# A change to a kernel

A Trainium2 kernel in raw Bass. Each change is traced through the code before it is run; then its result is given, and at the end why.

## The inputs

From the reference program:

~~~python
kernel_name = 'mk_sandwich_d1_jaxref_r8_a1e629'
~~~

The reference program's inputs, by name, type and shape:

~~~text
L0_attn_x: float32 [4, 256, 256]
L0_attn_Wq: float32 [256, 256]
L0_attn_Wk: float32 [256, 256]
L0_attn_Wv: float32 [256, 256]
L0_attn_Wo: float32 [256, 256]
L0_ffn_ln1_w: float32 [256]
L0_ffn_ln2_w: float32 [256]
L0_ffn_Wq: float32 [256, 4096]
L0_ffn_Wk: float32 [256, 512]
L0_ffn_Wv: float32 [256, 512]
L0_ffn_Wo: float32 [4096, 256]
L0_ffn_Wr: float32 [256, 32]
L0_ffn_expert_bias: float32 [32]
L0_ffn_Wg: float32 [32, 256, 128]
L0_ffn_Wu: float32 [32, 256, 128]
L0_ffn_Wd: float32 [32, 128, 256]
L0_ffn_Wsg: float32 [256, 128]
L0_ffn_Wsu: float32 [256, 128]
L0_ffn_Wsd: float32 [128, 256]
~~~

## The kernel

This version passes the check below. Parts that the changes do not touch are left out, as marked.

~~~python
from contextlib import ExitStack
import numpy as np
import concourse.bass as bass
from concourse import mybir
F32 = mybir.dt.float32
F32R = mybir.dt.float32r
BF16 = mybir.dt.bfloat16
ALU = mybir.AluOpType
ACT = mybir.ActivationFunctionType
AX = mybir.AxisListType.X
PART = 128
NB, SEQ, D = 4, 256, 256
# ... lines 13 to 18 left out
HPI, PAIRS = 8, 4
# ... lines 20 to 92 left out
class Turn:
# ... lines 94 to 115 left out
    def scalar(self, act):
        nc = self.m.nc
        for b in range(NB):
            act.wait_ge(self.turned, b + 1)
            for c in range(NC):
                scale = 1.0 if self.weight is None else self.weight[:, c:c + 1]
# ... lines 122 to 124 left out
    def vector(self, dve, b):
        nc = self.m.nc
        dve.wait_ge(self.hi_done, b + 1)
        for c in range(NC):
            scale = 1.0 if self.weight is None else self.weight[:, c:c + 1]
# ... lines 130 to 150 left out
                at = part * NC * D
                return m.a_wo[:, at:at + NC * D].rearrange("p (c n) -> p c n", c=NC)
            at = part * 2 * NC * A_QKV
            half = m.a_wqkv[:, at:at + 2 * NC * A_QKV]
            return half.rearrange("p (g c n) -> p c g n", g=2, c=NC)[:, :, :, i * PART:(i + 1) * PART]
        @block.sync
        def _(sp):
            x = dram["x"].rearrange("b (t p) d -> p (b t) d", p=PART)
            for t in range(NT):
                sp.dma_start(m.x[:, t, :], x[:, t, :]).then_inc(x_loaded[t], 16)
            sp.dma_start(m.rope[:], dram["rope"]).then_inc(tables_loaded, 16)
            for i, name in enumerate(("ln1_w", "ln2_w")):
                sp.dma_start(m.lnw[:, i, :], dram[name].rearrange("(c p) -> p c", p=PART),
                             allow_slow_non_contiguous=True).then_inc(tables_loaded, 16)
            for dst, src in group_weights(m, dram, 0):
                sp.dma_start(dst, src).then_inc(tables_loaded, 16)
            sp.wait_ge(tables_loaded, 16 * (3 + W_DMAS))
        @block.gpsimd
        def _(pool):
            for buf in (m.ident, m.ident16, m.mask):
                nc.gpsimd.memset(buf[:], 0.0).then_inc(zeroed, 1)
            pool.wait_ge(zeroed, 3)
            for buf in (m.ident, m.ident16):
                nc.gpsimd.affine_select(out=buf[:], in_=buf[:], compare_op=ALU.not_equal, fill=1.0,
                                        base=0, pattern=[[-1, PART]],
                                        channel_multiplier=1).then_inc(const_ready, 1)
            nc.gpsimd.affine_select(out=m.mask[:], in_=m.mask[:], compare_op=ALU.is_ge, fill=NEG,
                                    base=0, pattern=[[-1, PART]],
                                    channel_multiplier=1).then_inc(const_ready, 1)
            nc.gpsimd.memset(m.b_w[:, 2 * B_W:4 * B_W].bitcast(F32), 0.0)
        @block.tensor
        def _(pe):
            pe.wait_ge(const_ready, 3)
            for i in range(4):
                pe.wait_ge(w_loaded, 64)
                wait(pe, w_lo, i - 1)
                for r in range(NC):
                    for c in range(NC):
                        last = nc.tensor.transpose(w_bank(i)[:, c, r * PART:(r + 1) * PART],
                                                   w_nat[:, i, r, c * PART:(c + 1) * PART], m.ident[:])
                last.then_inc(w_turned, 1)
            turn.tensor(pe)
        def w_views(i, part):
            src = w_bank(i)
            if i < 3:
                src = src.rearrange("p c (g n) -> p c g n", g=2)
            return w_slot(i, part), src
        w_scale = [float(A_DH) ** -0.5, 1.0, 1.0, 1.0]
        @block.scalar
        def _(act):
            for i, name in enumerate(("a_wq", "a_wk", "a_wv", "a_wo")):
                act.dma_start(w_nat[:, i, :, :], dram[name].rearrange("(r p) n -> p r n", p=PART),
                              ).then_inc(w_loaded, 16)
            norm.scalar(act)
            for i in range(4):
                act.wait_ge(w_turned, i + 1)
                dst, src = w_views(i, 0)
                nc.scalar.activation(dst, src, ACT.Copy, scale=w_scale[i]).then_inc(w_hi, 1)
            turn.scalar(act)
        @block.vector
        def _(dve):
            nc.vector.memset(m.acc[:], 0.0)
            norm.vector(dve, lambda t: m.x[:, t, :], lambda t: dve.wait_ge(x_loaded[t], 16))
            for t in range(NT):
                norm.apply(m.rows[:, t, :], m.x[:, t, :], t).then_inc(turn.rows_ready, 1)
            for i in range(4):
                dve.wait_ge(w_hi, i + 1)
                dst, src = w_views(i, 1)
                hi, _ = w_views(i, 0)
                for c in range(NC):
                    last = nc.vector.scalar_tensor_tensor(
                        out=dst[:, c], in0=src[:, c], scalar=w_scale[i], in1=hi[:, c].bitcast(F32),
                        op0=ALU.mult, op1=ALU.subtract)
                last.then_inc(w_lo, 1)
            for b in range(NB):
                turn.vector(dve, b)
# ... lines 227 to 232 stand in the diff
        m.tag = tag
        sb, sem = self.sb, self.sem
        self.src_t = sb("src_t", [PART, SLOT], F32R)
        self.qt = sb("qt", [PART, 2, 2, 2 * SEQ], F32R)
        self.prob = sb("prob", [PART, PAIRS, 2, PCOLS])
        self.prob_t = sb("prob_t", [PART, 2, 2, 2 * PCOLS], F32R)
        self.negmax = sb("negmax", [PART, 2, 2, NTT])
        self.sums = sb("sums", [PART, PAIRS, 2 * NTT])
        self.rsum = sb("rsum", [PART, PAIRS, 2 * NTT])
        self.src_loaded = sem("src_loaded")
        self.unit_full = sem("unit_full")
        self.unit_free = sem("unit_free")
        self.qt_full = sem("qt_full")
        self.qt_hi = sem("qt_hi")
        self.qt_ready = sem("qt_ready")
        self.s_full = sem("s_full")
        self.max_ready = sem("max_ready")
        self.exp_done = sem("exp_done")
        self.rsum_ready = sem("rsum_ready")
        self.prob_ready = sem("prob_ready")
        self.pt_full = sem("pt_full")
        self.pt_hi = sem("pt_hi")
        self.pt_ready = sem("pt_ready")
        self.pv_done = sem("pv_done")
        self.o_hi = sem("o_hi")
        self.o_ready = sem("o_ready")
        self.w_done = sem("w_done")
        self.y_added = sem("y_added")
        self.v_raw = sem("v_raw")
        self.v_hi = sem("v_hi")
        self.v_ready = sem("v_ready")
        self.kt_ready = sem("kt_ready")
    def sb(self, name, shape, dt=F32):
        return self.m.sb(name, shape, dt, ctx=self.ctx)
    def sem(self, name):
        return self.m.sem(name, ctx=self.ctx)
    COPIED = 3
    def src(self, it, part, c, t):
        at = part * NC * SEQ + c * SEQ + t * PART
        if isinstance(it, int) and it < self.COPIED:
            at += self.batch(it) * SLOT
            return self.m.act_t[:, at:at + PART]
        return self.src_t[:, at:at + PART]
    def wait_src(self, pe, it):
        if not (isinstance(it, int) and it < self.COPIED):
            pe.wait_ge(self.src_loaded, 16 * (it - self.COPIED + 1))
    def pe_scores(self, pe, it, p, P):
        nc, m = self.m.nc, self.m
        wait(pe, self.qt_ready, P + 1)
        self.pe_wait_keys(pe, it, p)
        for h in range(2):
            wait(pe, self.exp_done, 2 * P - 1 + h)
            for t in range(NTT):
                lo, width = t * PART, (t + 1) * PART
                out = m.s_ps[:, h, lo:lo + width]
                diagonal = m.s_ps[:, h, lo + width - PART:lo + width]
                self.pe_score(out, it, p, h, t, width)
                last = nc.tensor.matmul(diagonal, m.ident16[:], m.mask[:], start=False, stop=True)
            last.then_inc(self.s_full, 1)
    def pe_prob_t(self, pe, p, P):
        nc, m = self.m.nc, self.m
        wait(pe, self.prob_ready, P + 1)
        wait(pe, self.pt_ready, P)
        for h in range(2):
            for at, col in ((h * SEQ, 0), (h * SEQ + PART, PART), (2 * SEQ + h * PART, 2 * PART)):
                last = nc.tensor.transpose(m.pt_ps[:, at:at + PART],
                                           self.prob[:, p, h, col:col + PART], m.ident[:])
        last.then_inc(self.pt_full, 1)
    def stage(self, it, p, lag):
        P = PAIRS * it + p - lag
        if isinstance(P, int) and not 0 <= P < PAIRS * self.ITS:
            return None
        return it + (p - lag) // PAIRS, (p - lag) % PAIRS, P
    def early_unit(self, p, units):
        return self.schedule[p][0] if units and self.schedule[p] else None
    def late_unit(self, it, p, units):
        if p == 0:
            known = isinstance(it, int) and not 0 < it < self.ITS
            return None if known or len(self.schedule[-1]) < 2 else (it, self.schedule[-1][1])
        return (it + 1, self.schedule[p - 1][1]) if units and len(self.schedule[p - 1]) > 1 else None
# ... lines 313 to 331 stand in the diff
        for h in range(2):
            wait(act, self.max_ready, 2 * P + 1 + h)
            for t in range(NTT):
                lo, width = t * PART, (t + 1) * PART
                k = 2 * h + t
                last = nc.scalar.activation(self.prob[:, p, h, lo:lo + width],
                                            m.s_ps[:, h, lo:lo + width], ACT.Exp,
                                            bias=self.negmax[:, p % 2, t, h:h + 1],
                                            accum_out=self.sums[:, p, k:k + 1])
            last.then_inc(self.exp_done, 1)
    def act_prob_t(self, act, p, P):
        wait(act, self.pt_full, P + 1)
        wait(act, self.pv_done, P - 1)
        self.m.nc.scalar.activation(self.prob_t[:, p % 2, 0, :], self.m.pt_ps[:, 0:2 * PCOLS],
                                    ACT.Copy).then_inc(self.pt_hi, 1)
    def slot_act(self, act, it, p, units=True):
        if prob := self.stage(it, p, 3):
# ... lines 349 to 358 stand in the diff
        if u is not None:
            self.act_unit(act, it + 1, u)
        if now and p == PAIRS - 1:
            self.act_values(act, it)
        if now and p == PAIRS - 2:
            self.act_weights(act, it)
    def dve_max(self, dve, p, P):
        nc, m = self.m.nc, self.m
        wait(dve, self.exp_done, 2 * P - 2)
        for h in range(2):
            wait(dve, self.s_full, 2 * P + 1 + h)
            for t in range(NTT):
                lo, width = t * PART, (t + 1) * PART
                last = nc.vector.tensor_reduce(self.negmax[:, p % 2, t, h:h + 1],
                                               m.s_ps[:, h, lo:lo + width], AX, ALU.max, negate=True)
            last.then_inc(self.max_ready, 1)
    def dve_normalise(self, dve, p, P):
        nc = self.m.nc
        wait(dve, self.exp_done, 2 * P + 2)
        nc.vector.reciprocal(self.rsum[:, p, :], self.sums[:, p, :]).then_inc(self.rsum_ready, 1)
        if self.POOL_NORMALISES:
            return
        wait(dve, self.rsum_ready, P + 1)
        for h in range(2):
            for t in range(NTT):
                lo, width = t * PART, (t + 1) * PART
                k = 2 * h + t
                row = self.prob[:, p, h, lo:lo + width]
                last = nc.vector.tensor_scalar(row, row, self.rsum[:, p, k:k + 1], None, ALU.mult)
        last.then_inc(self.prob_ready, 1)
    def pool_normalise(self, pool, p, P):
        wait(pool, self.rsum_ready, P + 1)
        rsum = self.rsum[:, p, :].rearrange("p (h t) -> p h t", h=2)
        for t in range(NTT):
            lo, width = t * PART, (t + 1) * PART
            rows = self.prob[:, p, :, lo:lo + width]
            last = self.m.nc.gpsimd.tensor_tensor(
                rows, rows, rsum[:, :, t:t + 1].to_broadcast([PART, 2, width]), ALU.mult)
        last.then_inc(self.prob_ready, 1)
    def dve_prob_t(self, dve, p, P):
        wait(dve, self.pt_hi, P + 1)
        self.m.nc.vector.tensor_tensor(self.prob_t[:, p % 2, 1, :], self.m.pt_ps[:, 0:2 * PCOLS],
                                       self.prob_t[:, p % 2, 0, :].bitcast(F32),
                                       ALU.subtract).then_inc(self.pt_ready, 1)
    def dve_add(self, dve, it):
        into = self.m.acc[:, bass.ds(self.batch(it) * (NTT * D), NTT * D)]
        wait(dve, self.w_done, self.projected(it))
        wait(dve, self.y_added, it)
        self.m.nc.vector.tensor_tensor(into, self.m.y_ps[:], into, ALU.add).then_inc(self.y_added, 1)
    def slot_dve(self, dve, it, p, units=True):
        if now := self.stage(it, p, 0):
# ... lines 410 to 419 stand in the diff
            self.dve_outputs(dve, *out)
        u = self.early_unit(p, units)
        if u is not None:
            self.dve_unit(dve, it + 1, u)
        if now and p == PAIRS - 1:
            self.dve_values(dve, it)
        if p == 0 and not (isinstance(it, int) and it < 2):
            self.dve_add(dve, it - 2)
    def run(self, eng, slot, middles):
        for it in range(2):
            for p in range(PAIRS):
                slot(eng, it, p)
        for first, last in middles:
            self.splitting = last <= self.ITS - NB
            with eng.Fori(first, last) as it:
                for p in range(PAIRS):
                    slot(eng, it, p)
        for p in range(PAIRS):
            slot(eng, self.ITS - 1, p, units=False)
        for P in range(PAIRS * self.ITS, PAIRS * self.ITS + self.DRAIN):
# ... lines 440 to 445 stand in the diff
        super().__init__(m, ctx, "a_")
        sb, sem = self.sb, self.sem
        rest = m.b_w[:, 2 * B_W:4 * B_W]
        def place(n, pattern, **sizes):
            nonlocal rest
            rest, taken = rest[:, n:], rest[:, 0:n]
            return taken.rearrange(pattern, **sizes)
        self.v = place(2 * NTT * HPI * PART, "p (a t h n) -> p a t h n", a=2, t=NTT, h=HPI)
        self.q_stack = place(NTT * HPI * PART, "p (t n) -> p t n", t=NTT)
        self.k_stack = place(NTT * HPI * STACK, "p (t n) -> p t n", t=NTT)
        self.kt = place(2 * PAIRS * SEQ, "p n -> p n")
        self.v_row = sb("v_row", [PART, 2 * NTT * HPI * A_DH])
        self.ot = sb("ot", [PART, 2, SEQ], F32R)
        self.w_raw_hi = sem("w_raw_hi")
        self.stack_hi = sem("stack_hi")
        self.stack_ready = sem("stack_ready")
    def slot_pool(self, pool, it, p, units=True):
        if before := self.stage(it, p, 1):
            self.pool_normalise(pool, *before[1:])
    @staticmethod
    def batch(it):
        return it // 2
    @staticmethod
    def projected(it):
        return it + 1
    def weights(self, part, c, group):
        at = part * 2 * NC * A_QKV + c * A_QKV
        return self.m.a_wqkv[:, bass.ds(group * (NC * A_QKV) + at, A_QKV)]
    def pe_unit(self, pe, it, u):
        nc, m = self.m.nc, self.m
        n = self.UNITS * it + u
        if u < NTT:
            self.wait_src(pe, it)
            wait(pe, self.unit_free, n)
            for c in range(NC):
                last = three(nc, m.pj_ps[:, 0:A_QKV], self.src(it, 0, c, u), self.src(it, 1, c, u),
                             self.weights(0, c, it % 2), self.weights(1, c, it % 2),
                             c == 0, c == NC - 1)
        else:
            wait(pe, self.stack_ready, NTT * (it + 1))
            wait(pe, self.unit_free, n)
            for q in range(2):
                pair = 2 * (u - NTT) + q
                for t in range(NTT):
                    at = q * SEQ + t * PART
                    last = nc.tensor.transpose(
                        m.pj_ps[:, at:at + PART],
                        self.k_stack[:, t, pair * PART:(pair + 1) * PART].bitcast(F32), m.ident[:])
        last.then_inc(self.unit_full, 1)
    def pe_queries_t(self, pe, it, p, P):
        nc, m = self.m.nc, self.m
        wait(pe, self.stack_ready, NTT * (it + 1))
        wait(pe, self.qt_ready, P)
        for h in range(2):
            at = (2 * p + h) * PART - (STACK if h else 0)
            for t in range(NTT):
                last = nc.tensor.transpose(m.qt_ps[:, h * SEQ + t * PART:h * SEQ + (t + 1) * PART],
                                           self.q_stack[:, t, at:at + PART].bitcast(F32), m.ident[:])
        last.then_inc(self.qt_full, 1)
    def pe_wait_keys(self, pe, it, p):
        if p % 2 == 0:
            wait(pe, self.kt_ready, 2 * it + p // 2 + 1)
    def keys(self, it, p, n):
        return self.kt[:, bass.ds((it % 2) * (PAIRS * SEQ) + p * SEQ, n)]
    def pe_score(self, out, it, p, h, t, width):
        at = h * SEQ + t * PART
        self.m.nc.tensor.matmul(out, self.qt[:, p % 2, 0, at:at + PART], self.keys(it, p, width),
                                start=True, stop=False)
    def pe_values(self, pe, it, p, P):
        nc, m = self.m.nc, self.m
        wait(pe, self.pt_ready, P + 1)
        if p == 0:
            wait(pe, self.v_ready, it + 1)
            wait(pe, self.o_ready, it)
        par = p % 2
        for h in range(2):
            head = 2 * p + h
# ... lines 523 to 530 left out
    def pe_project(self, pe, it, p, P):
        if p != PAIRS - 1:
# ... lines 533 to 542 left out
    def act_outputs(self, act, it, p, P):
        if p != PAIRS - 1:
# ... lines 545 to 549 left out
    def dve_outputs(self, dve, it, p, P):
        if p != PAIRS - 1:
# ... lines 552 to 563 left out
    def act_values(self, act, it):
        nc = self.m.nc
        wait(act, self.v_raw, NTT * (it + 1))
        wait(act, self.pv_done, PAIRS * it)
# ... lines 568 to 579 left out
    def act_queries(self, act, it, p, P):
        wait(act, self.qt_full, P + 1)
        wait(act, self.s_full, 2 * P - 2)
        self.m.nc.scalar.activation(self.qt[:, p % 2, 0, :], self.m.qt_ps[:],
                                    ACT.Copy).then_inc(self.qt_ready, 1)
# ... lines 585 to 595 left out
    def act_unit(self, act, it, u):
# ... lines 597 to 599 left out
        if u < NTT:
            wait(act, self.qt_full, PAIRS * it)
# ... lines 602 to 607 left out
        else:
            wait(act, self.s_full, 2 * PAIRS * (it - 1))
            nc.scalar.activation(self.keys(it, 2 * (u - NTT), 2 * SEQ), m.pj_ps[:],
                                 ACT.Copy).then_inc(self.kt_ready, 1)
            act.wait_ge(self.kt_ready, 2 * it + u - NTT + 1)
            act.sem_inc(self.unit_free, 1)
    def dve_unit(self, dve, it, u):
        if u >= NTT:
            return
        nc = self.m.nc
        wait(dve, self.stack_hi, NTT * it + u + 1)
        q, k, v, qs, ks = self.stack_views(u)
        nc.vector.tensor_tensor(qs[:, :, 2, :], q, qs[:, :, 0, :].bitcast(F32), ALU.subtract)
        nc.vector.tensor_tensor(ks[:, :, 1, :], k, ks[:, :, 0, :].bitcast(F32),
                                ALU.subtract).then_inc(self.stack_ready, 1)
        wait(dve, self.v_ready, it - 1)
        nc.vector.tensor_copy(self.values(it, u), v).then_inc(self.v_raw, 1)
        dve.wait_ge(self.v_raw, NTT * it + u + 1)
        dve.sem_inc(self.unit_free, 1)
    def build(self, dram):
        nc, m = self.m.nc, self.m
        middles = ((2, self.ITS - 1),)
        block = self.ctx.enter_context(nc.Block())
        @block.sync
        def _(sp):
            def load(it, b):
                if not isinstance(it, int):
                    sp.wait_ge(self.unit_full, self.UNITS * (it - 1) + NTT)
                sp.dma_start(self.src_t[:].bitcast(F32), self.m.act_t[:, bass.ds(b * SLOT, SLOT)].bitcast(F32),
                             ).then_inc(self.src_loaded, 16)
            load(self.COPIED, 1)
            with sp.Fori(2, NB) as b:
                load(2 * b, b)
                load(2 * b + 1, b)
            sp.wait_ge(self.src_loaded, 16 * (self.ITS - self.COPIED))
        @block.gpsimd
        def _(pool):
            for q in range(4):
                pool.wait_ge(self.w_raw_hi, q + 1)
                at = slice(q * WQUART, (q + 1) * WQUART)
                nc.gpsimd.tensor_tensor(m.b_w[:, B_W:2 * B_W][:, at], m.b_w_raw[:, at],
                                        m.b_w[:, at].bitcast(F32), ALU.subtract)
            self.run(pool, self.slot_pool, middles)
        @block.tensor
        def _(pe):
            for u in range(NTT):
                self.pe_unit(pe, 0, u)
            self.pe_queries_t(pe, 0, 0, 0)
            for u in range(NTT, self.UNITS):
                self.pe_unit(pe, 0, u)
            self.run(pe, self.slot_pe, middles)
        @block.scalar
        def _(act):
            def split_weights(q):
                at = slice(q * WQUART, (q + 1) * WQUART)
                nc.scalar.activation(m.b_w[:, at], m.b_w_raw[:, at], ACT.Copy).then_inc(self.w_raw_hi, 1)
            for u in range(NTT):
                split_weights(u)
                self.act_unit(act, 0, u)
            self.act_queries(act, 0, 0, 0)
            for u in range(NTT, self.UNITS):
                split_weights(u)
                self.act_unit(act, 0, u)
            self.run(act, self.slot_act, middles)
        @block.vector
        def _(dve):
            for u in range(self.UNITS):
                self.dve_unit(dve, 0, u)
            self.run(dve, self.slot_dve, middles)
W_DMAS = 4
def group_weights(m, dram, g):
    q = HPI * DH
    raw_in = m.b_w_raw[:, 0:B_WQ].rearrange("p (c n) -> p c n", c=NC)
    raw_out = m.b_w_raw[:, B_WQ:B_W].rearrange("p (h n) -> p h n", h=HPI)
    wq, wk, wv = (dram[n].rearrange("(c p) n -> p c n", p=PART) for n in ("b_wq", "b_wk", "b_wv"))
    wo = dram["b_wo"].rearrange("(h p) n -> p h n", p=DH)
    return [(raw_in[:, :, 0:q], wq[:, :, bass.ds(g * q, q)]),
            (raw_in[:, :, q:q + DH], wk[:, :, bass.ds(g * DH, DH)]),
            (raw_in[:, :, q + DH:q + 2 * DH], wv[:, :, bass.ds(g * DH, DH)]),
# ... lines 687 to 692 stand in the diff
    KV_OF = {KV0: 0, KV1: 1}
    ROT = {KV0: 0, KV1: 1, Q00: 2, Q01: 3, Q10: 4, Q11: 5}
    NROT = len(ROT)
    def __init__(self, m, ctx):
        super().__init__(m, ctx, "b_")
        sb, sem = self.sb, self.sem
        self.w, self.w_raw = m.b_w, m.b_w_raw
        self.raw = sb("raw", [PART, 2, 4 * DH])
        self.cos_part = sb("cos_part", [PART, 2, 4 * DH])
        self.sin_part = sb("sin_part", [PART, 2, 4 * DH])
        self.q_row = sb("q_row", [PART, 2, NTT, 4 * DH])
        self.k_row = sb("k_row", [PART, NTT, DH])
        self.v_row = sb("v_row", [PART, 2 * NTT * DH])
        self.kt = sb("kt", [PART, 2 * 2 * SEQ], F32R)
        self.v = sb("v", [PART, 2, NTT, DH], F32R)
        self.ot = sb("ot", [PART, 2, 2, 2 * SEQ], F32R)
        self.w_loaded = sem("w_loaded")
        self.w_hi = sem("w_hi")
        self.w_ready = sem("w_ready")
        self.raw_ready = sem("raw_ready")
        self.cos_ready = sem("cos_ready")
        self.sin_ready = sem("sin_ready")
        self.rotated = sem("rotated")
        self.kt_hi = sem("kt_hi")
    @staticmethod
    def batch(it):
        return it % NB
    @staticmethod
    def projected(it):
        return PAIRS * (it + 1)
    def w_at(self, it, part, offset, n):
        group = it // NB
        return self.w[:, bass.ds((group % 2) * (2 * B_W) + (part * B_W + offset), n)]
    def pe_unit(self, pe, it, u):
        nc, m = self.m.nc, self.m
        n = self.UNITS * it + u
        if u == self.KT:
            wait(pe, self.rotated, self.NROT * it + self.ROT[self.KV1] + 1)
            wait(pe, self.unit_free, n)
            for t in range(NTT):
                last = nc.tensor.transpose(m.pj_ps[:, t * PART:(t + 1) * PART], self.k_row[:, t, :],
                                           m.ident[:])
            last.then_inc(self.unit_full, 1)
            return
        self.wait_src(pe, it)
        wait(pe, self.w_ready, 4 * (it // NB) + 3)
        wait(pe, self.unit_free, n)
        if u in self.Q_OF:
            half, t = self.Q_OF[u]
            col, width = half * 4 * DH, 4 * DH
        else:
            t = self.KV_OF[u]
            col, width = HPI * DH, 2 * DH
        for c in range(NC):
            last = three(nc, m.pj_ps[:, 0:width], self.src(it, 0, c, t), self.src(it, 1, c, t),
                         self.w_at(it, 0, c * B_QKV + col, width),
                         self.w_at(it, 1, c * B_QKV + col, width), c == 0, c == NC - 1)
        last.then_inc(self.unit_full, 1)
    def pe_queries_t(self, pe, it, p, P):
        nc, m = self.m.nc, self.m
        half = p // 2
        unit = self.Q01 if half == 0 else self.Q11
        wait(pe, self.rotated, self.NROT * it + self.ROT[unit] + 1)
        wait(pe, self.qt_ready, P)
        for h in range(2):
            head = 2 * (p % 2) + h
            for t in range(NTT):
                at = h * SEQ + t * PART
                last = nc.tensor.transpose(m.qt_ps[:, at:at + PART],
                                           self.q_row[:, half, t, head * DH:(head + 1) * DH], m.ident[:])
        last.then_inc(self.qt_full, 1)
    def pe_wait_keys(self, pe, it, p):
        if p == 0:
            wait(pe, self.kt_ready, it + 1)
    def keys(self, it, part, n):
        return self.kt[:, bass.ds((it % 2) * (2 * SEQ) + part * SEQ, n)]
# ... lines 769 to 785 left out
    def pe_project(self, pe, it, p, P):
# ... lines 787 to 791 left out
        for h in range(2):
            for t in range(NTT):
# ... lines 794 to 796 left out
                last = three(nc, m.y_ps[:, t * D:(t + 1) * D], o(0), o(1), self.w_at(it, 0, row, D),
                             self.w_at(it, 1, row, D), p == 0 and h == 0 and t == 0,
                             p == PAIRS - 1 and h == 1 and t == NTT - 1, skip=True)
# ... lines 800 to 810 left out
    def act_values(self, act, it):
        wait(act, self.v_raw, NTT * (it + 1))
        wait(act, self.pv_done, PAIRS * it)
# ... lines 814 to 823 left out
    def act_queries(self, act, it, p, P):
        wait(act, self.qt_full, P + 1)
        wait(act, self.s_full, 2 * P - 2)
        self.m.nc.scalar.activation(self.qt[:, p % 2, 0, :], self.m.qt_ps[:],
                                    ACT.Copy).then_inc(self.qt_hi, 1)
# ... lines 829 to 833 left out
    def act_unit(self, act, it, u):
        nc, m = self.m.nc, self.m
        wait(act, self.unit_full, self.UNITS * it + u + 1)
        if u == self.KT:
            wait(act, self.s_full, 2 * PAIRS * (it - 1))
# ... lines 839 to 852 left out
    def dve_unit(self, dve, it, u):
        nc, m = self.m.nc, self.m
        if u == self.KT:
            wait(dve, self.kt_hi, it + 1)
            nc.vector.tensor_tensor(self.keys(it, 1, SEQ), m.pj_ps[:, 0:SEQ],
                                    self.keys(it, 0, SEQ).bitcast(F32),
                                    ALU.subtract).then_inc(self.kt_ready, 1)
            wait(dve, self.kt_ready, it + 1)
            dve.sem_inc(self.unit_free, 1)
            return
        r = self.NROT * it + self.ROT[u]
        wait(dve, self.raw_ready, r + 1)
        wait(dve, self.rotated, r - 1)
        out, x, factor = self.rotation(u, self.cos_part, 0)
        nc.vector.tensor_tensor(out, x, factor, ALU.mult).then_inc(self.cos_ready, 1)
    def rotation(self, u, product, kind):
        par = self.ROT[u] % 2
        if u in self.Q_OF:
            (_, t), heads, table = self.Q_OF[u], 4, 0
        else:
            t, heads, table = self.KV_OF[u], 1, 2
        halves = lambda x: x[:, par, 0:heads * DH].rearrange("p (h a d) -> p h a d", h=heads, a=2)
        factor = self.m.rope[:, table + kind, t, :].rearrange("p (a d) -> p a d", a=2)
        factor = factor.unsqueeze(1).to_broadcast([PART, heads, 2, DH // 2])
        x = halves(self.raw)
        return halves(product), x[:, :, ::-1, :] if kind else x, factor
    def pool_unit(self, pool, it, u):
        if u == self.KT:
            return
        nc = self.m.nc
        r = self.NROT * it + self.ROT[u]
        par = self.ROT[u] % 2
        wait(pool, self.raw_ready, r + 1)
        wait(pool, self.rotated, r - 1)
        out, x, factor = self.rotation(u, self.sin_part, 1)
        nc.gpsimd.tensor_tensor(out, x, factor, ALU.mult).then_inc(self.sin_ready, 1)
        wait(pool, self.cos_ready, r + 1)
        wait(pool, self.sin_ready, r + 1)
        if u in self.Q_OF:
            half, t = self.Q_OF[u]
            wait(pool, self.qt_full, PAIRS * (it - 1) + 2 * half + 2)
            out, n = self.q_row[:, half, t, :], 4 * DH
        else:
            t = self.KV_OF[u]
            wait(pool, self.unit_full, self.UNITS * (it - 1) + self.KT + 1)
            out, n = self.k_row[:, t, :], DH
        nc.gpsimd.tensor_tensor(out, self.cos_part[:, par, 0:n], self.sin_part[:, par, 0:n],
                                ALU.add).then_inc(self.rotated, 1)
    def quarter(self, it, part=None):
        q = (it % NB) * WQUART
        if part is None:
            return self.w_raw[:, bass.ds(q, WQUART)]
        group = it // NB + 1
        return self.w[:, bass.ds((group % 2) * (2 * B_W) + q + part * B_W, WQUART)]
    def act_weights(self, act, it):
        if not self.more_weights(it):
            return
        wait(act, self.w_loaded, 16 * W_DMAS * (it // NB + 1))
        wait(act, self.w_done, PAIRS * (it - 2))
        self.m.nc.scalar.activation(self.quarter(it, 0), self.quarter(it), ACT.Copy).then_inc(self.w_hi, 1)
    def slot_pool(self, pool, it, p, units=True):
        if not self.stage(it, p, 0):
            return
        if units:
            for u in self.schedule[p]:
                self.pool_unit(pool, it + 1, u)
        if p == PAIRS - 2 and self.more_weights(it):
            wait(pool, self.w_hi, it + 1)
            self.m.nc.gpsimd.tensor_tensor(self.quarter(it, 1), self.quarter(it),
                                           self.quarter(it, 0).bitcast(F32),
                                           ALU.subtract).then_inc(self.w_ready, 1)
    def more_weights(self, it):
        return it < B_ITS - NB if isinstance(it, int) else self.splitting
    def build(self, dram):
        nc, m = self.m.nc, self.m
        middles = ((2, self.ITS - NB), (self.ITS - NB, self.ITS - 1))
        block = self.ctx.enter_context(nc.Block())
        @block.sync
        def _(sp):
            def load_weights(g):
                wait(sp, self.w_ready, 4 * g)
                for dst, src in group_weights(m, dram, g):
                    sp.dma_start(dst, src).then_inc(self.w_loaded, 16)
            def load_batch(it, b):
                if not (isinstance(it, int) and it == self.COPIED):
# ... lines 938 to 943 stand in the diff
                load_batch(NB * g, 0)
                load_batch(NB * g + 1, 1)
                load_weights(g + 1)
                load_batch(NB * g + 2, 2)
                load_batch(NB * g + 3, 3)
            for b in range(NB):
                load_batch(NB * (KV - 1) + b, b)
            sp.wait_ge(self.src_loaded, 16 * (self.ITS - self.COPIED))
        @block.gpsimd
        def _(pool):
            pool.sem_inc(self.w_ready, 4)
            for u in range(self.UNITS):
                self.pool_unit(pool, 0, u)
            self.run(pool, self.slot_pool, middles)
        @block.tensor
        def _(pe):
            for u in range(self.UNITS):
                self.pe_unit(pe, 0, u)
            self.pe_queries_t(pe, 0, 0, 0)
            self.run(pe, self.slot_pe, middles)
        @block.scalar
        def _(act):
            for u in range(self.UNITS):
                self.act_unit(act, 0, u)
            self.act_queries(act, 0, 0, 0)
            self.run(act, self.slot_act, middles)
        @block.vector
        def _(dve):
            for u in range(self.UNITS):
                self.dve_unit(dve, 0, u)
            self.dve_queries(dve, 0, 0, 0)
            self.run(dve, self.slot_dve, middles)
def join(m):
    nc = m.nc
    m.tag = "join_"
    with ExitStack() as ctx:
        norms = [Norm(m, ctx, "ln_a"), Norm(m, ctx, "ln_f"), Norm(m, ctx, "rms", rms=True)]
        turn = Turn(m, ctx, "h", m.rows, m.act_t, m.lnw[:, 0, :])
        acc = m.acc[:].rearrange("p (t d) -> p t d", t=NT)
        done = m.sem("done", ctx=ctx)
        block = ctx.enter_context(nc.Block())
        @block.vector
        def _(dve):
            norms[0].vector(dve, lambda t: acc[:, t, :])
            for t in range(NT):
                norms[0].apply(m.rows[:, t, :], acc[:, t, :], t).then_inc(done, 1)
            for t in range(NT):
                dve.wait_ge(done, t + 1)
                nc.vector.tensor_tensor(m.x[:, t, :], m.x[:, t, :], m.rows[:, t, :],
                                        ALU.add).then_inc(done, 1)
            norms[1].vector(dve, lambda t: m.x[:, t, :], lambda t: dve.wait_ge(done, NT + t + 1))
            for t in range(NT):
                norms[1].apply(acc[:, t, :], m.x[:, t, :], t).then_inc(done, 1)
            norms[2].vector(dve, lambda t: acc[:, t, :], lambda t: dve.wait_ge(done, 2 * NT + t + 1))
            for t in range(NT):
                norms[2].apply(m.rows[:, t, :], acc[:, t, :], t).then_inc(turn.rows_ready, 1)
            for b in range(NB):
                turn.vector(dve, b)
        @block.scalar
        def _(act):
            for norm in norms:
                norm.scalar(act)
            turn.scalar(act)
        @block.tensor
        def _(pe):
            turn.tensor(pe)
def norm_two(m):
    nc = m.nc
    m.tag = "two_"
    with ExitStack() as ctx:
        norm = Norm(m, ctx, "rms", rms=True)
        turn = Turn(m, ctx, "h", m.rows, m.act_t, m.lnw[:, 1, :])
        acc = m.acc[:].rearrange("p (t d) -> p t d", t=NT)
        block = ctx.enter_context(nc.Block())
        @block.vector
        def _(dve):
            norm.vector(dve, lambda t: acc[:, t, :])
# ... lines 1021 to 1031 left out
def experts(m, dram):
# ... lines 1033 to 1036 left out
    with ExitStack() as ctx:
# ... lines 1038 to 1193 left out
        def act_expert(act, e, par, k):
# ... lines 1195 to 1197 left out
            if k is not None:
# ... lines 1199 to 1327 left out
def program(nc, dram):
    with ExitStack() as ctx:
# ... lines 1330 to 1345 left out
        with ExitStack() as early:
# ... lines 1347 to 1350 left out
            with ExitStack() as stage:
                AttentionA(m, stage).build(dram)
            join(m)
        with ExitStack() as stage:
            AttentionB(m, stage).build(dram)
        weights.close()
        with ExitStack() as late:
            m.tag = ""
            m.rows = m.sb("rows2", [PART, NT, D], ctx=late)
# ... lines 1360 to 1391 left out
~~~

## The check

Each version is built for the chip and then run in the instruction-level simulator with its race detector on. The run must end, and the outputs must be finite and agree with the reference within bounds. A version can fail by a data race, a semaphore race, a deadlock, NaN or inf, wrong values, a read of memory that it has not written, or a refusal by the build. The simulator fills memory that was never written with NaN and refuses most reads of bytes that still belong to an earlier tile.

## Change 1, to the kernel above

~~~diff
--- before.py
+++ after.py
@@ -227,6 +227,7 @@
 class Attention:
     DRAIN = 5
     ITS = UNITS = 0
+    QUERIES_LATE = None
     POOL_NORMALISES = False
     def __init__(self, m, ctx, tag):
         self.m, self.ctx = m, ctx
@@ -313,19 +314,24 @@
     def slot_pe(self, pe, it, p, units=True):
         if now := self.stage(it, p, 0):
             self.pe_scores(pe, *now)
-        if ahead := self.stage(it, p, -1):
+        if late := self.late_unit(it, p, units):
+            self.pe_unit(pe, *late)
+        ahead = self.stage(it, p, -1)
+        if ahead and p != self.QUERIES_LATE:
             self.pe_queries_t(pe, *ahead)
         if out := self.stage(it, p, 5):
             self.pe_project(pe, *out)
         if values := self.stage(it, p, 4):
             self.pe_values(pe, *values)
-        here = self.schedule[p] if units else ()
-        for u in here[:1]:
+        u = self.early_unit(p, units)
+        if u is not None and p != self.QUERIES_LATE:
             self.pe_unit(pe, it + 1, u)
         if prob := self.stage(it, p, 2):
             self.pe_prob_t(pe, *prob[1:])
-        for u in here[1:]:
-            self.pe_unit(pe, it + 1, u)
+        if ahead and p == self.QUERIES_LATE:
+            self.pe_queries_t(pe, *ahead)
+            if u is not None:
+                self.pe_unit(pe, it + 1, u)
     def act_exp(self, act, p, P):
         nc, m = self.m.nc, self.m
         wait(act, self.pt_full, P - PAIRS + 1)
@@ -349,10 +355,13 @@
             self.act_prob_t(act, *prob[1:])
         if late := self.late_unit(it, p, units):
             self.act_unit(act, *late)
-        if ahead := self.stage(it, p, -1):
+        ahead = self.stage(it, p, -1)
+        if ahead and p != self.QUERIES_LATE:
             self.act_queries(act, *ahead)
         if now := self.stage(it, p, 0):
             self.act_exp(act, *now[1:])
+        if ahead and p == self.QUERIES_LATE:
+            self.act_queries(act, *ahead)
         if out := self.stage(it, p, 4):
             self.act_outputs(act, *out)
         u = self.early_unit(p, units)
@@ -410,10 +419,10 @@
             self.dve_max(dve, *now[1:])
         if ahead := self.stage(it, p, -1):
             self.dve_queries(dve, *ahead)
+        if late := self.late_unit(it, p, units):
+            self.dve_unit(dve, *late)
         if prob := self.stage(it, p, 3):
             self.dve_prob_t(dve, *prob[1:])
-        if late := self.late_unit(it, p, units):
-            self.dve_unit(dve, *late)
         if before := self.stage(it, p, 1):
             self.dve_normalise(dve, *before[1:])
         if out := self.stage(it, p, 4):
@@ -440,6 +449,7 @@
             slot(eng, P // PAIRS, P % PAIRS, units=False)
 class AttentionA(Attention):
     ITS, UNITS = A_ITS, 4
+    QUERIES_LATE = PAIRS - 1
     POOL_NORMALISES = True
     schedule = ((), (), (0, 1), (2, 3))
     def __init__(self, m, ctx):
@@ -687,6 +697,7 @@
             (raw_out, wo[:, bass.ds(g * HPI, HPI), :])]
 class AttentionB(Attention):
     ITS, UNITS = B_ITS, 7
+    COPIED = 2
     KV0, KV1, Q00, Q01, KT, Q10, Q11 = range(7)
     schedule = ((KV0, KV1), (Q00, Q01), (KT,), (Q10, Q11))
     Q_OF = {Q00: (0, 0), Q01: (0, 1), Q10: (1, 0), Q11: (1, 1)}
@@ -938,6 +949,7 @@
                     sp.wait_ge(self.unit_full, self.UNITS * it)
                 sp.dma_start(self.src_t[:].bitcast(F32), m.act_t[:, b * SLOT:(b + 1) * SLOT].bitcast(F32),
                              ).then_inc(self.src_loaded, 16)
+            load_batch(2, 2)
             load_weights(1)
             load_batch(3, 3)
             with sp.Fori(1, KV - 1) as g:
~~~

### Trace

**1. Hunks, in order.**
- `QUERIES_LATE = None` is a new class constant. A overrides it with `PAIRS - 1` = 3, and B keeps None.
- `slot_pe`: the second unit of a slot moves to the next slot through `late_unit`, right after the scores. For A at p=3, the queries (qt_ps, qt_full) and then the early unit (pj_ps, unit_full) move behind `pe_prob_t`.
- `slot_act`: for A at p=3, `act_queries` moves behind `act_exp`.
- `slot_dve`: the late `dve_unit` moves ahead of `dve_prob_t`.
- B: `COPIED = 2`, and SP gains `load_batch(2, 2)` in front (src_t, src_loaded).

**2. Are units still issued once and in order?** `pe_unit` waits `unit_free >= UNITS*it + u`, so a swapped pair would deadlock.
- B schedule: slot 0 early KV0; slot 1 late KV1, early Q00; slot 2 late Q01, early KT; slot 3 has no late one (`schedule[2]` has length 1), early Q10; slot 0 of the next trip late Q11. The order is 0 to 6.
- A: slot 2 early 0; slot 3 late 1, early 2; next slot 0 late 3. The order is 0 to 3.
- First trip: at it=0, p=0 the test `not 0 < it < self.ITS` gives None, which is right because the prologue issued every unit of iteration 0.
- Last trip: `units=False`, it=ITS-1, p=0 still returns the late unit, while `early_unit` and the p>0 late branch return None.
- Drain: it=ITS gives None.
- Unit number 0 survives `u is not None`, and A's empty schedule entries give None. The count matches.

**3. Why B's COPIED changes, and does the source agree?** Q11 of iteration 2 is issued at p=0 inside `Fori(2, ...)`, where `it` is not an int. `src` then picks src_t and `wait_src` asks for 16*(2-2+1) = 16. Its six earlier units are issued at it=1 with int 2. `2 < 2` is false, so they use src_t with the same value 16.

Iterations 0 and 1 read act_t; Q11 of iteration 1 is issued at int it=1. The first load on SP is `load_batch(2, 2)`, batch 2 % 4 = 2, which is correct. A late unit of A at p=0 is u=3, the k_stack transpose, which reads no source, so A may keep 3.

**4. Can a load overwrite src_t too early?** `load_batch(2, 2)` equals COPIED, so it does not wait, and nothing in B's stage has used src_t yet. `load_batch(3, 3)` now waits `unit_full >= 21`, which is Q11 of iteration 2 completing. In the loop, g=1: it=4 waits 28, it=5 waits 35.

The Trainium skill's tensor-engine page says matmuls complete in program order, so the increment on a unit's last matmul covers its reads of src_t. PE reached that unit only after the full 16 of the previous load, so two loads never share src_loaded in flight. The loads cover 2, 3, then 4 through ITS-1: ITS-2 of them, as the last wait requires.

**5. Does the longer SP chain starve the weights?** `load_weights(1)` follows only the unwaited load and needs w_ready 4, which Pool gives at once; `act_weights` at it=0, p=2 needs w_loaded 64 and is served. For g=1, `load_weights(2)` sits behind `load_batch(5)`, which waits 35, Q11 of iteration 4, issued at it=4, p=0. ACT needs w_loaded 128 only at it=4, p=2. The w_ready value 8 is reached at it=3, p=2. PE's KV0 of iteration 5 at it=4, p=0 comes after Q11 of 4 in PE order, so `load_batch(5)` can proceed. No cycle appears.

**6. B's rotations and queries.** Slot 1 transposes queries for p=2, needing rotated through Q11 of the same iteration. Q11 is issued by PE, drained by ACT and multiplied by DVE in slot 0, and Pool's Q11 sits in its preceding slot 3 program. Slot 3 needs Q01 of it+1, issued in slot 2. KT in slot 2 needs KV1, issued in slot 1.

Pool's split at p=2 waits w_hi after its Q01 and before its Q10. ACT's `act_weights` ends slot 2 and depends on none of Q10. KT on ACT needs PE's KT, which needs rotated KV1, already in Pool's slot 0 program. These waits are met.

Reuse of q_row: half 1 of it+1 waits qt_full 4*it+4, the queries issued in slot 2; Q10 comes in slot 3. Weight-buffer reuse: at it=4g, p=2 ACT overwrites the buffer of group g-1, and by then it has consumed units of iteration 4g+1, so all units of 4g-1 are complete.

**7. A at p=3, the tightest slot.** Take it=1, P=7.
- PE: scores 7, unit 1 of it=2 (n=9), values, prob_t 5, queries P=8, unit 2.
- ACT: prob_t 4, unit 1, exp 7, queries 8, outputs, unit 2, values.
- DVE: max 7, queries, unit 1, prob_t 4, normalise 6, outputs, values.

Scores wait exp_done 13 and 14, ACT's slot 2 work. Unit 1 needs unit_free 9, freed by DVE's unit 0 in slot 2. DVE's unit 1 waits stack_hi from ACT, then frees. PE's prob_t 5 waits pt_ready 5, from DVE prob_t 4, which follows unit 1 on DVE and needs pt_hi 5, given first by ACT. `prob_ready` 6 is Pool's slot 2 work.

Queries 8 need stack_ready 2*(2+1)=6, given by DVE's unit 1, and qt_ready 8, given in slot 2. ACT's exp needs max_ready 15 and 16, before all that on DVE. No engine waits on something behind itself.

A's `dve_queries` is not printed. qt_ready comes straight from `act_queries`, so A has no printed second half. This DVE call stood ahead of unit 1 before too, and its place is unchanged.

**8. Overwrites in A.** qt half 0 for P=8 is rewritten after s_full 14, so scores through P=6 are done. Unit 3 of it=2 now runs at it=2, p=0. Its keys go to buffer it%2 after s_full 8*(2-1)=8, the end of iteration 0's scores, which last read that half. Scores at p=2 wait kt_ready 2*2+2=6, which this unit gives.

k_stack is rewritten by ACT for it=3 at p=2 after unit_full 4*3+1, so unit 3 of it=2 has completed. q_stack is guarded by `wait(act, self.qt_full, PAIRS * it)`: 12 for it=3, and query P=11 is issued in slot 2 ahead of unit 0.

**9. PSUM and semaphores.** Each pj_ps write still waits unit_free and each qt_ps write still waits qt_ready. The bank allocation is left out, so the share of banks is not judged. unit_free is raised by different engines, but each next unit needs the preceding free, so increments stay chained. No new operand form appears.

**10. Weighing.** No fault was found. The riskiest new access is the read of src_t by Q11 of iteration 2 at p=0 while the next load is queued. `sp.wait_ge(self.unit_full, self.UNITS * it)` with 21 closes it. What remains is doubt about unseen lines. The forecast is that this version passes.

Verdict before the run: it passes the check (chance of passing: 90 in 100).

### Result

The version passed the check.

## Why change 1 passed

A near version failed with a data race:

~~~text
RaceCondition: Single-core race (core 0)
READ(b_src_t) without proper synchronization with prior op WRITE(b_src_t) that updates b_src_loaded to 16, but this READ only waited on b_src_loaded >= 0. The prior op is SDMA packets on HWDGE queue of SP (qSPDynamicHW) engines 0,1,2,3,4,5,6,7,8,9,10,11,12,13,14,15 (#24 on engine 0).
Prior Instruction I-2273 :  SP DMACopy out=[dt.float32@b_src_t_set:[[1024, 128], [1, 1024]]] in=[dt.float32@act_t_set+3072:[[4096, 128], [1, 1024]]] queue=qSPDynamicHW mode=Copy oob_is_err=True cce_op=AluOpType.bypass single_packet=False ant_dge_precooked=False  update:S[b_src_loaded]+=16
[cut]
~~~

From that version to this one:

~~~diff
--- before.py
+++ after.py
@@ -698,4 +698,5 @@
 class AttentionB(Attention):
     ITS, UNITS = B_ITS, 7
+    COPIED = 2
     KV0, KV1, Q00, Q01, KT, Q10, Q11 = range(7)
     schedule = ((KV0, KV1), (Q00, Q01), (KT,), (Q10, Q11))
@@ -949,4 +950,5 @@
                 sp.dma_start(self.src_t[:].bitcast(F32), m.act_t[:, b * SLOT:(b + 1) * SLOT].bitcast(F32),
                              ).then_inc(self.src_loaded, 16)
+            load_batch(2, 2)
             load_weights(1)
             load_batch(3, 3)
~~~

The place that could most easily break is Q11 of B's iteration 2. `late_unit` now issues it at p == 0 inside `Fori(2, ...)`, where `it` is no Python int. `src` and `wait_src` both choose by `isinstance(it, int) and it < self.COPIED`, so this unit reads `src_t` and waits `src_loaded` for 16 * (it - COPIED + 1).

With `COPIED = 2` that is 16 at it = 2, and `load_batch(2, 2)` is the DMA that supplies it. The other units of iteration 2 that read a source (all but KT), issued with the int 2, take the same branch and value.

The near version differs only by those two lines, so COPIED is the base class's 3. The wait becomes 16 * (2 - 3 + 1) = 0, and the first load is `load_batch(3, 3)`, which waits for nothing. The message reports this: a READ of `b_src_t` that "only waited on b_src_loaded >= 0" against an SP write from `act_t_set+3072`, which is 3 * 1024, batch 3. The reader is cut off; likely it is this Q11 matmul.

The rule, from the code and the message: a read of a DMA's destination must be synchronized with the DMA's completion, here by a wait that is met only once the DMA's full increment has arrived.

On a chip. No chip run of this version is shown, and a pass in the simulator leaves that open.

The trace in hindsight. Step 3 decided it, with the right cause: the non-int `it`, the wait of 16 and the added load. Step 4 recounts correctly: 21, 28 and 35, and ITS-2 loads.

Step 3 is false in one count: its "six earlier units" include KT, which returns in `pe_unit` before `wait_src` and reads `k_row`, so five of them use `src_t`; its conclusion stands. Step 6 is right that "Pool's Q11 sits in its preceding slot 3 program": `slot_pool` issues Q11 of `it + 1` at p == 3.

Step 7's remark on `dve_queries` and step 9's on PSUM banks rest on left-out lines. The pass settles both in the simulator only.

To carry over. When work moves across the edge of a runtime loop, re-evaluate every choice made by `isinstance(it, int)` and compute the wait value at the first loop trip: a wait of 0 orders nothing.
